# A change to a kernel

A Trainium2 kernel in raw Bass for eight cores. Each change is traced through the code before it is run; then its result is given, and at the end why.

## The inputs

From the reference program:

~~~python
kernel_name = 'mk_seq_preln_d1_jaxref_1024_7fe36c'
def setup_inputs(seed: int = 0):
    np.random.seed(seed)
    _w = jnp.asarray
    def _L0_attn_setup():
        import jax, jax.numpy as jnp
        import numpy as np
        C_EXP = 8.0
        key = jax.random.key(seed)
        k1, k2, k3, k4 = jax.random.split(key, 4)
        B, T, D = (8, 4096, 1024)
        x = jax.random.normal(k1, (B, T, D), dtype=jnp.float32)
        W_r = jax.random.normal(k2, (D, D), dtype=jnp.float32) * (1.0 / np.sqrt(D))
        W_i = jax.random.normal(k3, (D, D), dtype=jnp.float32) * (1.0 / np.sqrt(D))
        lambd = jax.random.normal(k4, (D,), dtype=jnp.float32)
        return {'x': x, 'W_r': W_r, 'W_i': W_i, 'lambd': lambd}
    _L0_attn_in = _L0_attn_setup()
    def _L0_ffn_setup():
        import jax, jax.numpy as jnp
        import numpy as np
        EPS = 1e-06
        LN_EPS = 1e-05
        def _absmean_core(W):
            gamma = jnp.mean(jnp.abs(W)) + EPS
            Ws = W / gamma
            Wq = jnp.sign(Ws) * jnp.minimum(jnp.round(jnp.abs(Ws)), 1.0)
            return (Wq, gamma)
        @jax.custom_vjp
        def absmean(W):
            return _absmean_core(W)[0]
        def _absmean_fwd(W):
            Wq, gamma = _absmean_core(W)
            return (Wq, gamma)
        def _absmean_bwd(gamma, g):
            return (g / gamma,)
        absmean.defvjp(_absmean_fwd, _absmean_bwd)
        def layernorm(x, w, b, eps=LN_EPS):
            mu = jnp.mean(x, axis=-1, keepdims=True)
            var = jnp.mean((x - mu) ** 2, axis=-1, keepdims=True)
            return (x - mu) * jax.lax.rsqrt(var + eps) * w + b
        key = jax.random.key(seed)
        k1, k2, k3 = jax.random.split(key, 3)
        d, h = (1024, 4096)
        B, T = (8, 2048)
        return {'x': jax.random.normal(k1, (B, T, d), jnp.float32), 'W_fc': jax.random.normal(k2, (h, d), jnp.float32), 'ln_w': jnp.ones((h,), jnp.float32), 'ln_b': jnp.zeros((h,), jnp.float32), 'W_proj': jax.random.normal(k3, (d, h), jnp.float32)}
    _L0_ffn_in = _L0_ffn_setup()
    _d = {
        "L0_attn_x": _L0_attn_in["x"],
        "L0_attn_W_r": _L0_attn_in["W_r"],
        "L0_attn_W_i": _L0_attn_in["W_i"],
        "L0_attn_lambd": _L0_attn_in["lambd"],
        "L0_ffn_W_fc": _L0_ffn_in["W_fc"],
        "L0_ffn_ln_w": _L0_ffn_in["ln_w"],
        "L0_ffn_ln_b": _L0_ffn_in["ln_b"],
        "L0_ffn_W_proj": _L0_ffn_in["W_proj"],
    }
    _x0 = _d["L0_attn_x"]
    _d["L0_attn_x"] = jax.random.normal(jax.random.fold_in(jax.random.key(seed), 1), (16, 2048, 1024), dtype=_x0.dtype)
    del _x0
    return _d
~~~

## The kernel

This version passes the check below.

~~~python
import numpy as np
import ml_dtypes
from contextlib import ExitStack
import concourse.bass as bass
import concourse.mybir as mybir
from concourse.bass_utils import run_bass_kernel_spmd
F32 = mybir.dt.float32
BF16 = mybir.dt.bfloat16
FP8 = mybir.dt.float8e4
I8 = mybir.dt.int8
AF = mybir.ActivationFunctionType
ALU = mybir.AluOpType
D = 1024
ND = 8
H = 4096
NH = 32
T = 512
NSUP = 8
EPS = 1e-5
QEPS = 1e-6
ENGS = ("sync", "tensor", "vector", "scalar", "gpsimd")
SEM_OF = {"tensor": "pe", "vector": "v", "scalar": "s", "gpsimd": "g"}
class Prog:
    def __init__(self, nc, es):
        self.nc = nc
        self.es = es
        self.queue = {e: [] for e in ENGS}
        self.handle = {}
        self.count = {}
        self.seen = {e: {} for e in ENGS}
        for name in SEM_OF.values():
            self.sem(name)
    def sem(self, name):
        self.handle[name] = self.es.enter_context(self.nc.semaphore(name))
        self.count[name] = 0
    def op(self, eng, fn):
        name = SEM_OF[eng]
        self.count[name] += 1
        h = self.handle[name]
        self.queue[eng].append(lambda E, fn=fn, h=h: fn(E).then_inc(h, 1))
        return (name, self.count[name])
    def quiet(self, eng, fn):
        self.queue[eng].append(fn)
    def dma(self, out, in_, name, eng="sync"):
        if name not in self.handle:
            self.sem(name)
        self.count[name] += 16
        h = self.handle[name]
        self.queue[eng].append(lambda E, o=out, i=in_, h=h: E.dma_start(o, i).then_inc(h, 16))
        return (name, self.count[name])
    def wait(self, eng, *toks):
        for tok in toks:
            if tok is None:
                continue
            name, v = tok
            assert 0 < v <= self.count[name], (name, v)
            if self.seen[eng].get(name, 0) >= v:
                continue
            self.seen[eng][name] = v
            h = self.handle[name]
            self.queue[eng].append(lambda E, h=h, v=v: E.wait_ge(h, v))
def build_nc():
    nc = bass.Bass("TRN2", target_bir_lowering=False, detect_race_conditions=True)
    es = ExitStack()
    p = Prog(nc, es)
    Xd = nc.dram_tensor("x", [NSUP, 128, ND * T], F32, kind="ExternalInput")
    WR = nc.dram_tensor("wr", [ND, 128, D], F32, kind="ExternalInput")
    WI = nc.dram_tensor("wi", [ND, 128, D], F32, kind="ExternalInput")
    WFC = nc.dram_tensor("wfc", [NH, 128, D], F32, kind="ExternalInput")
    WP = nc.dram_tensor("wp", [NH, 128, D], F32, kind="ExternalInput")
    LAM = nc.dram_tensor("lam", [128, ND], F32, kind="ExternalInput")
    LNW = nc.dram_tensor("lnw", [128, NH], F32, kind="ExternalInput")
    LNB = nc.dram_tensor("lnb", [128, NH], F32, kind="ExternalInput")
    Yd = nc.dram_tensor("y", [NSUP, 128, ND * T], F32, kind="ExternalOutput")
    sb = lambda name, shape, dt: es.enter_context(nc.sbuf_tensor(name, shape, dt))
    wr_q = sb("wr_q", [128, ND * D], BF16)
    wi_q = sb("wi_q", [128, ND * D], BF16)
    wfc_f = sb("wfc_f", [128, 8 * D], F32)
    wp_f = sb("wp_f", [128, 8 * D], F32)
    g_f = sb("g_f", [128, 8 * D], F32)
    xb = [sb("xb0", [128, ND * T], F32), sb("xb1", [128, ND * T], F32)]
    ln_f = [sb("ln0", [128, 2 * D], F32), sb("ln1", [128, 2 * D], F32)]
    t_a = sb("t_a", [128, 2 * T], F32)
    t_q = sb("t_q", [128, 2 * T], F32)
    rs_t = sb("rs_t", [128, T], F32)
    mb_t = sb("mb_t", [128, T], F32)
    r3_t = sb("r3_t", [128, 2 * T], F32)
    stx = sb("stx", [128, 2 * T], BF16)
    stq = sb("stq", [128, 2 * T], BF16)
    gsq_f = sb("gsq_f", [128, D], F32)
    tmp = sb("tmp", [128, 2 * T], F32)
    qi = sb("qi", [128, 2 * D], I8)
    ones_bf = sb("ones_bf", [128, 128], BF16)
    ones_f = sb("ones_f", [128, 128], F32)
    lam_pp = sb("lam_pp", [128, ND], F32)
    lnmc = sb("lnmc", [128, ND], F32)
    lnw_pp = sb("lnw_pp", [128, NH], F32)
    lnb_pp = sb("lnb_pp", [128, NH], F32)
    lnwb = sb("lnwb", [128, NH * 4], BF16)
    cw = sb("cw", [128, ND * 4], F32)
    cws = sb("cws", [128, ND * 2], F32)
    carry = sb("carry", [128, ND], F32)
    acc = sb("acc", [128, 2 * NH], F32)
    thr = sb("thr", [128, 4], F32)
    cst = sb("cst", [128, 2], F32)
    gp = es.enter_context(nc.psum_tensor("gp", [128, 4 * T], F32))
    yp = es.enter_context(nc.psum_tensor("yp", [128, 2 * T], F32))
    pY = [yp[:, 0:T], yp[:, T:2 * T]]
    pS = es.enter_context(nc.psum_tensor("pS", [128, T], F32))
    pQ = es.enter_context(nc.psum_tensor("pQ", [128, T], F32))
    wfc_q = wfc_f[:, :].bitcast(FP8)
    wp_q = wp_f[:, :].bitcast(FP8)
    gsq = gsq_f[:, :].bitcast(BF16)
    rs3_t = r3_t[:, 0:T]
    rm3_t = r3_t[:, T:2 * T]
    g_sb = g_f[:, :].bitcast(BF16)
    ln = [ln_f[0][:, :].bitcast(BF16), ln_f[1][:, :].bitcast(BF16)]
    ch = lambda buf, c: buf[:, c * T:(c + 1) * T]
    bank = lambda b: gp[:, b * T:(b + 1) * T]
    regions = {"F": wfc_f, "P": wp_f, "G": g_f, "X": xb[1], "A": ln_f[0], "L": ln_f[1], "Q": gsq_f, "R": r3_t}
    def place(name):
        n = int(name[1])
        return regions[name[0]][:, n * D:(n + 1) * D]
    pool_free = [[], [], [], []]
    y_free = [[], []]
    s_free = [[], []]
    x_tok = {}
    def load_x(k, c):
        x_tok[(k, c)] = p.dma(ch(xb[k % 2], c), Xd[k, :, c * T:(c + 1) * T], f"d_x{k % 2}{c}")
    def load_x_pair(k, c):
        tk = p.dma(xb[k % 2][:, c * T:(c + 2) * T], Xd[k, :, c * T:(c + 2) * T], f"d_x{k % 2}{c}")
        x_tok[(k, c)] = x_tok[(k, c + 1)] = tk
    for c in range(0, ND, 2):
        load_x_pair(0, c)
    t_lam = p.dma(lam_pp[:, :], LAM[:, :], "d_lam")
    t_lnw = p.dma(lnw_pp[:, :], LNW[:, :], "d_lnw")
    t_lnb = p.dma(lnb_pp[:, :], LNB[:, :], "d_lnb")
    wcast = {}
    p.wait("gpsimd", x_tok[(0, 2)])
    for e in range(ND):
        for key, dst, src in (("r", wr_q, WR), ("i", wi_q, WI)):
            wcast[(key, e)] = p.dma(dst[:, e * D:(e + 1) * D], src[e, :, :], f"d_w{key}{e}", "gpsimd")
    FC_PLACE = ("F0 G0 Q0 P0 F1 P1 P2 X0 F2 P3 X1 P4 F3 G1 X2 P5 "
                "F4 X3 P6 P7 F5 G2 L0 G3 F6 L1 R0 G4 F7 G5 G6 G7").split()
    fc_tile = {}
    p.wait("sync", wcast[("i", 4)])
    for h in range(NH):
        fc_tile[h] = p.dma(place(FC_PLACE[h]), WFC[h, :, :], "d_" + FC_PLACE[h])
    p.op("vector", lambda E: E.memset(cst[:, 0:1], EPS))
    p.op("vector", lambda E: E.memset(ones_bf[:, :], 1.0))
    tok_ones = p.op("vector", lambda E: E.memset(ones_f[:, :], 1.0 / 32))
    p.wait("vector", t_lnw, t_lnb)
    lnwb_v = lnwb[:, :].rearrange("p (c four) -> p c four", four=4)
    for j, src in ((0, lnw_pp), (2, lnb_pp)):
        tk = p.op("vector", lambda E, j=j, s=src: E.tensor_copy(lnwb_v[:, :, j], s[:, :]))
        p.wait("vector", tk)
        tok_lnwb = p.op("vector", lambda E, j=j, s=src: E.tensor_tensor(
            lnwb_v[:, :, j + 1], s[:, :], lnwb_v[:, :, j], ALU.subtract))
    p.wait("scalar", t_lam, tok_ones)
    tk = p.op("scalar", lambda E: E.activation(lnmc[:, :], lam_pp[:, :], AF.Exp, scale=-1.0))
    p.wait("scalar", tk)
    tk = p.op("scalar", lambda E: E.activation(lnmc[:, :], lnmc[:, :], AF.Ln, bias=1.0))
    p.wait("scalar", tk)
    tok_clam = p.op("scalar", lambda E: E.activation(lnmc[:, :], lnmc[:, :], AF.Ln, scale=8.0))
    st_use = [None, None]
    st_n = 0
    def stat_prep(k, c, x_ready, copy_on="scalar"):
        nonlocal st_n
        sl = st_n % 2
        st_n += 1
        buf = xb[k % 2]
        p.wait(copy_on, x_ready, st_use[sl])
        if copy_on == "vector":
            t1 = p.op("vector", lambda E: E.tensor_copy(ch(stx, sl), ch(buf, c)))
        else:
            t1 = p.op("scalar", lambda E: E.activation(ch(stx, sl), ch(buf, c), AF.Copy))
        p.wait("scalar", x_ready, st_use[sl])
        t2 = p.op("scalar", lambda E: E.activation(ch(stq, sl), ch(buf, c), AF.Square))
        return sl, t1, t2
    def stat_mm(prep, c, bS, bQ, free):
        sl, t1, t2 = prep
        p.wait("tensor", t1, t2, tok_ones)
        if c == 0:
            p.wait("tensor", *free[0], *free[1])
        p.quiet("tensor", lambda E: E.matmul(bS[:, :], ones_bf[:, :], ch(stx, sl), start=(c == 0), stop=(c == ND - 1)))
        st_use[sl] = p.op("tensor", lambda E: E.matmul(bQ[:, :], ones_bf[:, :], ch(stq, sl), start=(c == 0), stop=(c == ND - 1)))
        return st_use[sl]
    def rows_var(tok_stat, bS, bQ, free, n, RS, MB, old):
        p.wait("scalar", tok_stat, *old)
        p.op("scalar", lambda E: E.activation(MB[:, :], bS[:, :], AF.Copy, scale=-1.0 / n))
        ts = p.op("scalar", lambda E: E.activation(RS[:, :], bS[:, :], AF.Square, scale=1.0 / n))
        free[0] = [ts]
        p.wait("vector", tok_stat, ts)
        tv = p.op("vector", lambda E: E.scalar_tensor_tensor(RS[:, :], bQ[:, :], 1.0 / n, RS[:, :], ALU.mult, ALU.subtract))
        free[1] = [tv]
        return tv
    def rows_rs(tv, RS):
        p.wait("scalar", tv)
        tk = p.op("scalar", lambda E: E.activation(RS[:, :], RS[:, :], AF.Ln, bias=cst[:, 0:1]))
        p.wait("scalar", tk)
        return p.op("scalar", lambda E: E.activation(RS[:, :], RS[:, :], AF.Exp, scale=-0.5))
    def rows_a(tok_stat, bS, bQ, free, n, RS, MB, old):
        return rows_rs(rows_var(tok_stat, bS, bQ, free, n, RS, MB, old), RS)
    def table_for(func):
        p.quiet("scalar", lambda E: E.activation(cst[:, 1:2], cst[:, 0:1], func))
    def rows_b(tok_rs, RS, MB):
        p.wait("vector", tok_rs)
        tk = p.op("vector", lambda E: E.tensor_tensor(MB[:, :], MB[:, :], RS[:, :], ALU.mult))
        p.wait("vector", tk)
        return tk
    ln_tok = {}
    applied = []
    tmp_n = 0
    def tmp_slot():
        nonlocal tmp_n
        tmp_n += 1
        return tmp[:, (tmp_n % 2) * T:(tmp_n % 2 + 1) * T]
    def apply_ln(k, c, key):
        buf, out, tt = xb[k % 2], ln[k % 2], tmp_slot()
        p.wait("vector", x_tok[(k, c)])
        tk = p.op("vector", lambda E: E.tensor_tensor(tt, ch(buf, c), rs_t[:, :], ALU.mult))
        p.wait("vector", tk)
        tk = p.op("vector", lambda E: E.tensor_tensor(ch(out, c), tt, mb_t[:, :], ALU.add))
        ln_tok[(k, key, c)] = tk
        applied[:] = [tk]
        return tk
    mm_tok, a_tok, q_tok, l3_tok, qm_tok, e5_tok, x1_tok, scan_tok = {}, {}, {}, {}, {}, {}, {}, {}
    def gates_mm(k, e):
        q = e % 2
        p.wait("tensor", wcast[("i", e)])
        for half, wq in ((0, wr_q), (1, wi_q)):
            b = 2 * q + half
            p.wait("tensor", *pool_free[b])
            for d in range(ND):
                p.wait("tensor", ln_tok[(k, 1, d)])
                fn = lambda E, d=d, b=b, wq=wq: E.matmul(
                    bank(b), wq[:, e * D + d * 128:e * D + (d + 1) * 128], ch(ln[k % 2], d),
                    start=(d == 0), stop=(d == ND - 1))
                if half == 1 and d == ND - 1:
                    mm_tok[(k, e)] = p.op("tensor", fn)
                else:
                    p.quiet("tensor", fn)
    def gates_act_1(k, e):
        q = e % 2
        pair = gp[:, 2 * q * T:(2 * q + 2) * T]
        p.wait("scalar", mm_tok[(k, e)])
        return p.op("scalar", lambda E: E.activation(pair, pair, AF.Exp, scale=-1.0))
    def gates_act_2(k, e, tk):
        q = e % 2
        pair = gp[:, 2 * q * T:(2 * q + 2) * T]
        p.wait("scalar", tk)
        tk = p.op("scalar", lambda E: E.activation(pair, pair, AF.Ln, bias=1.0))
        p.wait("scalar", tk, tok_clam)
        if (k, e) in prev2:
            p.wait("scalar", scan_tok[prev2[(k, e)]])
        tk = p.op("scalar", lambda E: E.activation(ch(t_a, q), bank(2 * q), AF.Exp, scale=-1.0, bias=lnmc[:, e:e + 1]))
        pool_free[2 * q] = [tk]
        p.wait("scalar", tk)
        a_tok[(k, e)] = p.op("scalar", lambda E: E.activation(ch(t_a, q), ch(t_a, q), AF.Exp, scale=-1.0))
    def gates_q(k, e):
        q = e % 2
        p.wait("vector", a_tok[(k, e)])
        if (k, e) in prev2:
            p.wait("vector", x1_tok[prev2[(k, e)]])
        q_tok[(k, e)] = p.op("vector", lambda E: E.scalar_tensor_tensor(
            ch(t_q, q), ch(t_a, q), -1.0, ch(t_a, q), ALU.mult, ALU.mult))
    def gates_l3(k, e):
        q = e % 2
        p.wait("scalar", q_tok[(k, e)])
        l3_tok[(k, e)] = p.op("scalar", lambda E: E.activation(ch(t_q, q), ch(t_q, q), AF.Ln, bias=1.0))
    def gates_qm(k, e):
        q = e % 2
        p.wait("vector", l3_tok[(k, e)], mm_tok[(k, e)])
        qm_tok[(k, e)] = p.op("vector", lambda E: E.scalar_tensor_tensor(
            ch(t_q, q), ch(t_q, q), 0.5, bank(2 * q + 1), ALU.mult, ALU.subtract))
        pool_free[2 * q + 1] = [qm_tok[(k, e)]]
    def gates_e5(k, e):
        q = e % 2
        p.wait("scalar", qm_tok[(k, e)])
        e5_tok[(k, e)] = p.op("scalar", lambda E: E.activation(ch(t_q, q), ch(t_q, q), AF.Exp))
    def gates_scan(k, e):
        q = e % 2
        p.wait("vector", e5_tok[(k, e)])
        tk = p.op("vector", lambda E: E.tensor_tensor(ch(t_q, q), ch(t_q, q), ch(ln[k % 2], e), ALU.mult))
        p.wait("vector", tk)
        init = 0.0 if k % 4 == 0 else carry[:, e:e + 1]
        scan_tok[(k, e)] = p.op("vector", lambda E: E.tensor_tensor_scan(
            ch(t_q, q), ch(t_a, q), ch(t_q, q), init, ALU.mult, ALU.add))
    def gates_x1(k, e):
        q = e % 2
        buf = xb[k % 2]
        p.wait("vector", scan_tok[(k, e)])
        p.op("vector", lambda E: E.tensor_copy(carry[:, e:e + 1], t_q[:, q * T + T - 1:q * T + T]))
        x1_tok[(k, e)] = p.op("vector", lambda E: E.tensor_tensor(ch(buf, e), ch(buf, e), ch(t_q, q), ALU.add))
    order = [(k, e) for k in range(NSUP) for e in range(ND)]
    prev2 = {order[i]: order[i - 2] for i in range(2, len(order))}
    def gate_step(k, e, prep2, pe_fill=None, mid=None, copy_on="scalar"):
        gates_mm(k, e)
        if pe_fill:
            pe_fill()
        t1 = gates_act_1(k, e)
        if mid:
            mid()
        if e >= 1:
            gates_e5(k, e - 1)
        gates_act_2(k, e, t1)
        if e >= 1:
            gates_scan(k, e - 1)
        gates_q(k, e)
        if e >= 1:
            gates_x1(k, e - 1)
        if e >= 2:
            prep2[e - 2] = stat_prep(k, e - 2, x1_tok[(k, e - 2)], copy_on)
        gates_l3(k, e)
        gates_qm(k, e)
        if e >= 3:
            stat_mm(prep2[e - 3], e - 3, pS, pQ, s_free)
    def gate_tail(k, prep2, copy_on="scalar"):
        gates_e5(k, 7)
        prep2[6] = stat_prep(k, 6, x1_tok[(k, 6)], copy_on)
        gates_scan(k, 7)
        gates_x1(k, 7)
        prep2[7] = stat_prep(k, 7, x1_tok[(k, 7)], copy_on)
    def tail_stat(prep2, c):
        return stat_mm(prep2[c], c, pS, pQ, s_free)
    fc_tok, gelu_tok, gs_tok, sc_tok, st3_tok = {}, {}, {}, {}, {}
    wfc_ready = {}
    pend_tok = {}
    gsq_use = [None, None, None, None]
    gsq_first = []
    def fc_group(k, h):
        p.wait("tensor", wfc_ready.get(h) if k == 0 else None, *pool_free[h % 4])
        for d in range(ND):
            p.wait("tensor", ln_tok[(k, 2, d)])
            fn = lambda E, d=d: E.matmul(
                bank(h % 4), wfc_q[:, h * D + d * 128:h * D + (d + 1) * 128], ch(ln[k % 2], d),
                start=(d == 0), stop=(d == ND - 1))
            if d == ND - 1:
                fc_tok[(k, h)] = p.op("tensor", fn)
            else:
                p.quiet("tensor", fn)
    def gelu(k, h):
        p.wait("scalar", fc_tok[(k, h)], pend_tok.get((k - 1, ND - 1)))
        gelu_tok[(k, h)] = p.op("scalar", lambda E: E.activation(ch(g_sb, h), bank(h % 4), AF.Gelu))
        pool_free[h % 4] = [gelu_tok[(k, h)]]
    def gsquare(k, h):
        sl = h % 4
        p.wait("vector", gelu_tok[(k, h)], gsq_use[sl], *gsq_first)
        gs_tok[(k, h)] = p.op("vector", lambda E: E.tensor_tensor(ch(gsq, sl), ch(g_sb, h), ch(g_sb, h), ALU.mult))
    def stat3(k, b):
        p.wait("tensor", gs_tok[(k, 4 * b + 3)])
        if b == 0:
            p.wait("tensor", *s_free[0], *s_free[1])
        for out, src in ((pS, lambda j: ch(g_sb, 4 * b + j)), (pQ, lambda j: ch(gsq, j))):
            for j in range(4):
                fn = lambda E, out=out, j=j, m=src(j): E.matmul(
                    out[32 * j:32 * j + 32, :], ones_bf[:, 0:32], m, start=(b == 0), stop=(b == NH // 4 - 1))
                if out is pQ and j == 3:
                    tk = p.op("tensor", fn)
                else:
                    p.quiet("tensor", fn)
        for j in range(4):
            gsq_use[j] = tk
            st3_tok[(k, 4 * b + j)] = tk
    def sums3_out(k, old):
        p.wait("scalar", st3_tok[(k, NH - 1)], *old)
        ts = p.op("scalar", lambda E: E.activation(rs3_t[:, :], pS[:, :], AF.Copy))
        p.wait("vector", st3_tok[(k, NH - 1)], *old)
        tv = p.op("vector", lambda E: E.tensor_copy(rm3_t[:, :], pQ[:, :]))
        return ts, tv
    def sums3_mm(toks):
        p.wait("tensor", *toks)
        p.quiet("tensor", lambda E: E.matmul(pS[:, :], ones_f[:, :], rs3_t[:, :], start=True, stop=True))
        return p.op("tensor", lambda E: E.matmul(pQ[:, :], ones_f[:, :], rm3_t[:, :], start=True, stop=True))
    def rows3(tok):
        rs3 = rows_a(tok, pS, pQ, s_free, H, rs3_t, rm3_t, [])
        rows_b(rs3, rs3_t, rm3_t)
    def gscale(k, h):
        p.wait("vector", st3_tok[(k, h)])
        sc_tok[(k, h)] = p.op("vector", lambda E: E.tensor_scalar_mul(ch(g_sb, h), ch(g_sb, h), lnw_pp[:, h:h + 1]))
    def apply_halves(k, key):
        out = []
        for c in range(ND):
            st = {}
            def first(c=c, st=st):
                st["tt"] = tmp_slot()
                p.wait("vector", x_tok[(k, c)], *ln_first.get((k, c // 4), []))
                st["tk"] = p.op("vector", lambda E: E.tensor_tensor(st["tt"], ch(xb[k % 2], c), rs_t[:, :], ALU.mult))
            def second(c=c, st=st):
                p.wait("vector", st["tk"])
                tk = p.op("vector", lambda E: E.tensor_tensor(ch(ln[k % 2], c), st["tt"], mb_t[:, :], ALU.add))
                ln_tok[(k, key, c)] = tk
                applied[:] = [tk]
            out += [first, second]
        return out
    ln_first = {}
    PREP_AT = {0: 0, 1: 1, 3: 2, 4: 3, 6: 4, 7: 5, 9: 6, 10: 7}
    def feed(k, ln1_next, before_gelu=None, late=0):
        prep1 = {}
        rows1 = var1 = None
        fill = []
        for h in range(NH):
            if h == 0:
                table_for(AF.Gelu)
            fc_group(k, h)
            if h >= 4 and h % 4 == 0:
                stat3(k, h // 4 - 1)
            if before_gelu:
                before_gelu(h)
            gelu(k, h)
            gsquare(k, h)
            if h >= 4:
                gscale(k, h - 4)
            if ln1_next is not None:
                n = h - late
                if n in PREP_AT:
                    c = PREP_AT[n]
                    prep1[c] = stat_prep(ln1_next, c, x_tok[(ln1_next, c)])
                if n - 2 in PREP_AT:
                    c = PREP_AT[n - 2]
                    tok_st1 = stat_mm(prep1[c], c, pY[0], pY[1], y_free)
                if n == 13:
                    var1 = rows_var(tok_st1, pY[0], pY[1], y_free, D, rs_t, mb_t, applied)
                if n == 15:
                    rows1 = rows_rs(var1, rs_t)
                if n == 16:
                    rows_b(rows1, rs_t, mb_t)
                    fill = apply_halves(ln1_next, 1)
                for _ in range(-(-len(fill) // (NH - h))):
                    fill.pop(0)()
        assert not fill
    def feed_rest(k):
        stat3(k, NH // 4 - 1)
        for h in range(NH - 4, NH):
            gscale(k, h)
    y_tok, evac_tok, store_tok, cw_tok = {}, {}, {}, {}
    wp_ready = {}
    def y_part(k, d, kh0, kh1):
        b = d % 2
        if kh0 == 0:
            p.wait("tensor", *y_free[b])
            if k == 0:
                p.wait("tensor", *[wp_ready[i] for i in range(4 * d, 4 * d + 4)])
        for kh in range(kh0, kh1):
            p.wait("tensor", sc_tok[(k, kh)])
            fn = lambda E, kh=kh: E.matmul(
                pY[b][:, :], wp_q[:, (d * NH + kh) * 128:(d * NH + kh + 1) * 128], ch(g_sb, kh),
                start=(kh == 0), stop=(kh == NH - 1))
            if kh == NH - 1:
                y_tok[(k, d)] = p.op("tensor", fn)
                pend_tok[(k, d)] = y_tok[(k, d)]
            else:
                p.quiet("tensor", fn)
    def y_group(k, d):
        y_part(k, d, 0, NH)
    def evac(k, d):
        b = d % 2
        buf, tt = xb[k % 2], tmp_slot()
        p.wait("vector", y_tok[(k, d)])
        tk = p.op("vector", lambda E: E.tensor_tensor(tt, pY[b][:, :], rs3_t[:, :], ALU.mult))
        y_free[b] = [tk]
        p.wait("vector", tk, cw_tok[d])
        tk = p.op("vector", lambda E: E.scalar_tensor_tensor(tt, rm3_t[:, :], cws[:, 2 * d:2 * d + 1], tt, ALU.mult, ALU.add))
        p.wait("vector", tk)
        evac_tok[(k, d)] = p.op("vector", lambda E: E.scalar_tensor_tensor(
            ch(buf, d), tt, cws[:, 2 * d + 1:2 * d + 2], ch(buf, d), ALU.add, ALU.add))
        p.wait("sync", evac_tok[(k, d)])
        store_tok[(k, d)] = p.dma(Yd[k, :, d * T:(d + 1) * T], ch(buf, d), f"d_y{d}")
        if k + 2 < NSUP:
            if d >= 1:
                p.wait("sync", store_tok[(k, d - 1)])
                load_x(k + 2, d - 1)
            if d == ND - 1:
                p.wait("sync", store_tok[(k, d)])
                load_x(k + 2, d)
    def total_to_inv(col0, col):
        p.wait("tensor", *y_free[0], tok_ones)
        tg = p.op("tensor", lambda E: E.matmul(pY[0][:, 0:NH], ones_f[:, :], acc[:, col0:col0 + NH], start=True, stop=True))
        p.wait("vector", tg)
        tk = p.op("vector", lambda E: E.tensor_reduce(thr[:, col:col + 1], pY[0][:, 0:NH], mybir.AxisListType.X, ALU.add))
        y_free[0] = [tk]
        p.wait("vector", tk)
        tk = p.op("vector", lambda E: E.tensor_scalar(thr[:, col:col + 1], thr[:, col:col + 1], 32.0 / (H * D), QEPS, ALU.mult, ALU.add))
        p.wait("vector", tk)
        return p.op("vector", lambda E: E.reciprocal(thr[:, col + 1:col + 2], thr[:, col:col + 1]))
    def abs_act(src, tok_in, col, out):
        p.wait("scalar", tok_in)
        return p.op("scalar", lambda E: E.activation(out, src, AF.Abs, accum_out=acc[:, col:col + 1]))
    def abs_dve(src, tok_in, col):
        p.wait("vector", tok_in)
        return p.op("vector", lambda E: E.tensor_reduce(acc[:, col:col + 1], src, mybir.AxisListType.X, ALU.add,
                                                        apply_absolute_value=True))
    qi_use = [None, None]
    qi_n = 0
    def quant(eng, src, tok_in, tok_inv, col, dst, dst_free):
        nonlocal qi_n
        sl = qi_n % 2
        qi_n += 1
        q8 = qi[:, sl * D:(sl + 1) * D]
        inv = thr[:, col + 1:col + 2]
        p.wait(eng, tok_in, tok_inv, qi_use[sl])
        if eng == "vector":
            ta = p.op("vector", lambda E: E.tensor_scalar_mul(q8, src, inv))
        else:
            ta = p.op("scalar", lambda E: E.activation(q8, src, AF.Copy, scale=inv))
        p.wait("vector", ta, *dst_free)
        tb = p.op("vector", lambda E: E.tensor_scalar(dst, q8, 1.0, -1.0, ALU.min, ALU.max, saturate=False))
        qi_use[sl] = tb
        return ta, tb
    for c in range(ND):
        pr = stat_prep(0, c, x_tok[(0, c)], "vector")
        tk = stat_mm(pr, c, pY[0], pY[1], y_free)
    p.wait("scalar", t_lam, tok_ones)
    tl = p.op("scalar", lambda E: E.activation(lnmc[:, :], lam_pp[:, :], AF.Exp, scale=-1.0))
    p.wait("scalar", tl)
    tl = p.op("scalar", lambda E: E.activation(lnmc[:, :], lnmc[:, :], AF.Ln, bias=1.0))
    p.wait("scalar", tl)
    tok_clam = p.op("scalar", lambda E: E.activation(lnmc[:, :], lnmc[:, :], AF.Ln, scale=8.0))
    r1 = rows_a(tk, pY[0], pY[1], y_free, D, rs_t, mb_t, applied)
    rows_b(r1, rs_t, mb_t)
    for c in range(ND):
        apply_ln(0, c, 1)
    fc_abs = {}
    def fc_abs_dve(h):
        fc_abs[h] = abs_dve(place(FC_PLACE[h]), fc_tile[h], h)
    act_abs = []
    def fc_abs_act(h, junk):
        if len(act_abs) >= 2:
            p.wait("scalar", act_abs[-2])
        fc_abs[h] = abs_act(place(FC_PLACE[h]), fc_tile[h], h, junk)
        act_abs.append(fc_abs[h])
    DURING_GATES = {3: ((0,), (1,)), 4: ((2, 3), (4,)), 5: ((5, 6), (7,)), 6: ((8, 9), (10,)), 7: ((11, 12), (13,))}
    prep2 = {}
    for e in range(ND):
        gate_step(0, e, prep2, copy_on="vector")
        if e in DURING_GATES:
            on_dve, on_act = DURING_GATES[e]
            for h in on_dve:
                fc_abs_dve(h)
            for h in on_act:
                if not act_abs:
                    p.wait("scalar", *y_free[0], *y_free[1])
                if act_abs:
                    p.wait("scalar", act_abs[-1])
                fc_abs_act(h, yp[:, :])
    tail_stat(prep2, 5)
    gate_tail(0, prep2, "vector")
    tail_stat(prep2, 6)
    st2 = tail_stat(prep2, 7)
    p.wait("scalar", act_abs[-1])
    fc_abs_act(14, yp[:, :])
    y_free[0] = y_free[1] = [fc_abs[14]]
    v2 = rows_var(st2, pS, pQ, s_free, D, rs_t, mb_t, applied)
    r2 = rows_rs(v2, rs_t)
    rows_b(r2, rs_t, mb_t)
    for c in range(ND):
        apply_ln(0, c, 2)
    p.wait("scalar", x1_tok[(0, 7)])
    for h in range(15, 28):
        fc_abs_act(h, (t_a, t_q)[h % 2][:, :])
    p.wait("scalar", fc_abs[26], fc_abs[27])
    for h in range(28, NH):
        fc_abs_dve(h)
    p.wait("tensor", fc_abs[27], fc_abs[NH - 1])
    tok_inv_fc = total_to_inv(0, 0)
    wp_in, wp_abs = {}, {}
    p_order = [int(z[1]) for z in FC_PLACE if z[0] == "P"]
    wp_seq = [(8 + n, p_order[n % 8]) for n in range(24)] + [(i, i) for i in p_order]
    p_done = {}
    wp_next = 0
    def wp_load():
        nonlocal wp_next
        while wp_next < NH and wp_seq[wp_next][1] in p_done:
            i, s = wp_seq[wp_next]
            p.wait("sync", p_done.pop(s))
            wp_in[i] = p.dma(place(f"P{s}"), WP[i, :, :], f"d_P{s}")
            wp_next += 1
    wp_n = 0
    def wp_abs_next():
        nonlocal wp_n
        i, s = wp_seq[wp_n]
        src = place(f"P{s}")
        if i >= 8 and wp_n % 3 != 2:
            wp_abs[i] = abs_act(src, wp_in[i], NH + i, src)
        else:
            wp_abs[i] = abs_dve(src, wp_in[i], NH + i)
        p_done[s] = wp_abs[i]
        wp_n += 1
        wp_load()
    fc_a = {}
    def fc_quant(h):
        eng = "vector" if h % 4 == 3 else "scalar"
        z = FC_PLACE[h]
        fc_a[z], wfc_ready[h] = quant(eng, place(z), fc_tile[h], tok_inv_fc, 0, wfc_q[:, h * D:(h + 1) * D], [])
        if z[0] == "X":
            p.wait("sync", fc_a[z])
            load_x_pair(1, 2 * int(z[1]))
        if z[0] == "P":
            p_done[int(z[1])] = fc_a[z]
            wp_load()
    def feed0_gelu(h):
        if h < 14:
            fc_quant(4 + 2 * h)
            fc_quant(5 + 2 * h)
        if h % 4 == 0:
            p.wait("scalar", fc_a[f"G{h // 4}"])
        if h == 16:
            ln_first[(1, 0)] = [fc_a["L0"]]
            ln_first[(1, 1)] = [fc_a["L1"]]
        while wp_n < NH and wp_n in wp_in_order() and h >= 5 + 0.85 * wp_n:
            wp_abs_next()
    def wp_in_order():
        return range(wp_next)
    for h in range(4):
        fc_quant(h)
    gsq_first[:] = [fc_a["Q0"]]
    feed(0, 1, before_gelu=feed0_gelu, late=5)
    while wp_n < NH:
        wp_abs_next()
    wp_src = {i: (place(f"P{i}"), wp_in[i]) for i in range(8)}
    slot_of = {}
    rot = [f"P{s}" for s in range(2, 8)] + ["A0", "A1", "Q0"]
    used_at = {"A0": -3, "A1": -2, "Q0": -1}
    for i in range(8, NH):
        ok = [z for z in rot if z[0] != "P" or 4 * int(z[1]) > i]
        z = min(ok, key=lambda z: (used_at.get(z, int(z[1]))))
        slot_of[i] = z
        used_at[z] = 100 + i
    slot_read = {"A0": [fc_tok[(0, NH - 1)]], "A1": [fc_tok[(0, NH - 1)]]}
    wp_a = {}
    pending = list(range(8, NH))
    def wp_reload(i):
        z = slot_of[i]
        p.wait("sync", *slot_read[z])
        wp_src[i] = (place(z), p.dma(place(z), WP[i, :, :], "d_" + z))
    def slot_ready(i):
        z = slot_of[i]
        users = ([int(z[1])] if z[0] == "P" else []) + [j for j in range(8, i) if slot_of[j] == z]
        return z in slot_read and all(u in wp_a for u in users)
    def wp_reloads():
        while pending and slot_ready(pending[0]):
            wp_reload(pending.pop(0))
    def wp_quant(i):
        src, tok_in = wp_src[i]
        eng = "vector" if i % 4 == 3 else "scalar"
        wp_a[i], wp_ready[i] = quant(eng, src, tok_in, tok_inv_p[0], 2, wp_q[:, i * D:(i + 1) * D],
                                     slot_read.get(f"P{i // 4}", []) if i // 4 != i else [])
        slot_read[f"P{i}" if i < 8 else slot_of[i]] = [wp_a[i]]
        wp_reloads()
    def cw_mm(d):
        b = d % 2
        p.wait("tensor", *[wp_ready[i] for i in range(4 * d, 4 * d + 4)], tok_lnwb, *y_free[b])
        for kh in range(NH):
            fn = lambda E, kh=kh: E.matmul(
                pY[b][:, 0:4], wp_q[:, (d * NH + kh) * 128:(d * NH + kh + 1) * 128], lnwb[:, 4 * kh:4 * kh + 4],
                start=(kh == 0), stop=(kh == NH - 1))
            if kh == NH - 1:
                tk = p.op("tensor", fn)
            else:
                p.quiet("tensor", fn)
        return tk
    def cw_out(d, tk):
        b = d % 2
        p.wait("vector", tk)
        tk = p.op("vector", lambda E: E.tensor_copy(cw[:, 4 * d:4 * d + 4], pY[b][:, 0:4]))
        y_free[b] = [tk]
        p.wait("vector", tk)
        v = cw[:, 4 * d:4 * d + 4].rearrange("p (a two) -> p a two", two=2)
        cw_tok[d] = p.op("vector", lambda E: E.tensor_tensor(cws[:, 2 * d:2 * d + 2], v[:, :, 0], v[:, :, 1], ALU.add))
    tok_inv_p = []
    def weights_step(n):
        if n == 0:
            slot_read["Q0"] = [st3_tok[(0, NH - 1)]]
            wp_reloads()
        for i in range(4 * n, 4 * n + 4):
            wp_quant(i)
    def half(k, n):
        y_part(k, n // 2, n % 2 * 16, n % 2 * 16 + 16)
    def gates_with_projection(k):
        prep2 = {}
        out3 = {}
        def fill_0():
            feed_rest(k - 1)
        def mid_0():
            out3["toks"] = sums3_out(k - 1, [evac_tok[(k - 2, ND - 1)]])
        def fill_1():
            out3["mm"] = sums3_mm(out3["toks"])
            half(k - 1, 0)
        def mid_1():
            rows3(out3["mm"])
        table_for(AF.Exp)
        gate_step(k, 0, prep2, fill_0, mid_0)
        gate_step(k, 1, prep2, fill_1, mid_1)
        for e in range(2, ND):
            gate_step(k, e, prep2, lambda: half(k - 1, e - 1))
            if e in (3, 5, 7):
                evac(k - 1, (e - 3) // 2)
        half(k - 1, 7)
        return prep2
    def gates_with_weights():
        prep2 = {}
        out3 = {}
        def fill_0():
            feed_rest(0)
            p.wait("tensor", *[wp_abs[i] for i, s in wp_seq])
            tok_inv_p.append(total_to_inv(NH, 2))
        def mid_0():
            out3["toks"] = sums3_out(0, [fc_a["R0"]])
            weights_step(0)
        def fill_1():
            out3["mm"] = sums3_mm(out3["toks"])
            out3["cw"] = cw_mm(0)
        def mid_1():
            rows3(out3["mm"])
            weights_step(1)
        table_for(AF.Exp)
        gate_step(1, 0, prep2, fill_0, mid_0)
        gate_step(1, 1, prep2, fill_1, mid_1)
        cw_out(0, out3["cw"])
        for e in range(2, ND):
            def fill():
                half(0, e - 2)
                if e % 2 == 1:
                    out3["cw"] = cw_mm((e - 1) // 2)
            gate_step(1, e, prep2, fill, lambda: weights_step(e))
            if e % 2 == 1:
                cw_out((e - 1) // 2, out3["cw"])
            if e in (4, 6):
                evac(0, (e - 4) // 2)
        half(0, 6)
        half(0, 7)
        evac(0, 2)
        cw_out(4, cw_mm(4))
        return prep2
    for k in range(1, NSUP):
        prep2 = gates_with_projection(k) if k > 1 else gates_with_weights()
        tail_stat(prep2, 5)
        gate_tail(k, prep2)
        y_part(k - 1, 4, 0, 9)
        evac(k - 1, 3)
        tail_stat(prep2, 6)
        y_part(k - 1, 4, 9, 20)
        if k == 1:
            cw_out(5, cw_mm(5))
        st2 = tail_stat(prep2, 7)
        y_part(k - 1, 4, 20, NH)
        r2 = rows_a(st2, pS, pQ, s_free, D, rs_t, mb_t, applied)
        y_part(k - 1, 5, 0, 16)
        evac(k - 1, 4)
        if k == 1:
            cw_out(6, cw_mm(6))
        y_part(k - 1, 5, 16, NH)
        rows_b(r2, rs_t, mb_t)
        for c in range(5):
            apply_ln(k, c, 2)
        y_group(k - 1, 6)
        evac(k - 1, 5)
        if k == 1:
            cw_out(7, cw_mm(7))
            p.wait("vector", *slot_read["A0"], *slot_read["A1"])
            gsq_first[:] = slot_read["Q0"]
        for c in range(5, ND):
            apply_ln(k, c, 2)
        y_group(k - 1, 7)
        evac(k - 1, 6)
        evac(k - 1, 7)
        feed(k, k + 1 if k + 1 < NSUP else None)
    k = NSUP - 1
    table_for(AF.Exp)
    y_part(k, 0, 0, 16)
    feed_rest(k)
    out3 = sums3_out(k, [evac_tok[(k - 1, ND - 1)]])
    y_part(k, 0, 16, NH)
    rows3(sums3_mm(out3))
    for d in range(1, ND):
        y_group(k, d)
        evac(k, d - 1)
    evac(k, ND - 1)
    for d in range(ND):
        p.wait("sync", store_tok[(NSUP - 1, d)])
    with nc.Block() as blk:
        @blk.sync
        def _(E):
            for f in p.queue["sync"]:
                f(E)
        @blk.tensor
        def _(E):
            for f in p.queue["tensor"]:
                f(E)
        @blk.vector
        def _(E):
            for f in p.queue["vector"]:
                f(E)
        @blk.scalar
        def _(E):
            for f in p.queue["scalar"]:
                f(E)
        @blk.gpsimd
        def _(E):
            for f in p.queue["gpsimd"]:
                f(E)
    es.close()
    return nc
_NC_CACHE = None
def kernel(L0_attn_x, L0_attn_W_r, L0_attn_W_i, L0_attn_lambd,
           L0_ffn_W_fc, L0_ffn_ln_w, L0_ffn_ln_b, L0_ffn_W_proj):
    global _NC_CACHE
    f32 = lambda a: np.asarray(a, dtype=np.float32)
    x = f32(L0_attn_x).reshape(16, 4, T, ND, 128).transpose(0, 1, 4, 3, 2)
    x = np.ascontiguousarray(x).reshape(16 * 4, 128, ND * T)
    tiles = lambda w, m, c: np.ascontiguousarray(
        f32(w).reshape(m, 128, c, 128).transpose(0, 3, 2, 1))
    wr = tiles(L0_attn_W_r, ND, ND).reshape(ND, 128, D)
    wi = tiles(L0_attn_W_i, ND, ND).reshape(ND, 128, D)
    wfc = tiles(L0_ffn_W_fc, NH, ND).reshape(NH, 128, D)
    wp = tiles(L0_ffn_W_proj, ND, NH).reshape(ND, 128, 4, 8, 128).transpose(0, 2, 1, 3, 4)
    wp = np.ascontiguousarray(wp).reshape(NH, 128, D)
    lam = np.ascontiguousarray(f32(L0_attn_lambd).reshape(ND, 128).T)
    lnw = np.ascontiguousarray(f32(L0_ffn_ln_w).reshape(NH, 128).T)
    lnb = np.ascontiguousarray(f32(L0_ffn_ln_b).reshape(NH, 128).T)
    if _NC_CACHE is None:
        _NC_CACHE = build_nc()
    nc = _NC_CACHE
    in_maps = []
    for c in range(8):
        in_maps.append({
            "x": np.ascontiguousarray(x[NSUP * c:NSUP * (c + 1)]),
            "wr": wr, "wi": wi, "wfc": wfc, "wp": wp,
            "lam": lam, "lnw": lnw, "lnb": lnb,
        })
    res = run_bass_kernel_spmd(nc, in_maps, core_ids=list(range(8)))
    y = np.concatenate([np.asarray(res.results[c]["y"]) for c in range(8)], axis=0)
    y = y.reshape(16, 4, 128, ND, T).transpose(0, 1, 4, 3, 2).reshape(16, 4 * T, D)
    return np.ascontiguousarray(y, dtype=np.float32)
~~~

## The check

Each version is built for the chip and then run in the instruction-level simulator with its race detector on. The run must end, and the outputs must be finite and agree with the reference within bounds. A version can fail by a data race, a semaphore race, a deadlock, NaN or inf, wrong values, a read of memory that it has not written, or a refusal by the build. The simulator fills memory that was never written with NaN and refuses most reads of bytes that still belong to an earlier tile.

## Change 1, to the kernel above

~~~diff
--- before.py
+++ after.py
@@ -185,6 +185,29 @@
         p.quiet("tensor", lambda E: E.matmul(bS[:, :], ones_bf[:, :], ch(stx, sl), start=(c == 0), stop=(c == ND - 1)))
         st_use[sl] = p.op("tensor", lambda E: E.matmul(bQ[:, :], ones_bf[:, :], ch(stq, sl), start=(c == 0), stop=(c == ND - 1)))
         return st_use[sl]
+    def stat_pair(preps, c, buf, free):
+        p.wait("tensor", *preps[c][1:], *preps[c + 1][1:], tok_ones)
+        if c == 0:
+            p.wait("tensor", *free[0])
+        for first, src in ((0, stx), (64, stq)):
+            for j in range(2):
+                sl = preps[c + j][0]
+                fn = lambda E, first=first, src=src, j=j, sl=sl: E.matmul(
+                    buf[first + 32 * j:first + 32 * j + 32, :], ones_bf[:, 0:32], ch(src, sl),
+                    start=(c == 0), stop=(c == ND - 2))
+                if first and j:
+                    tk = p.op("tensor", fn)
+                else:
+                    p.quiet("tensor", fn)
+        st_use[0] = st_use[1] = tk
+        return tk
+    def sums_out(tok_stat, buf, dst, old):
+        p.wait("scalar", tok_stat, *old)
+        return p.op("scalar", lambda E: E.activation(dst[:, :], buf[:, :], AF.Copy))
+    def sums_mm(tok, src, bS, bQ, free):
+        p.wait("tensor", tok, *free[1])
+        p.quiet("tensor", lambda E: E.matmul(bS[:, :], ones_f[0:64, :], src[0:64, :], start=True, stop=True))
+        return p.op("tensor", lambda E: E.matmul(bQ[:, :], ones_f[64:128, :], src[64:128, :], start=True, stop=True))
     def rows_var(tok_stat, bS, bQ, free, n, RS, MB, old):
         p.wait("scalar", tok_stat, *old)
         p.op("scalar", lambda E: E.activation(MB[:, :], bS[:, :], AF.Copy, scale=-1.0 / n))
@@ -313,16 +336,14 @@
             prep2[e - 2] = stat_prep(k, e - 2, x1_tok[(k, e - 2)], copy_on)
         gates_l3(k, e)
         gates_qm(k, e)
-        if e >= 3:
-            stat_mm(prep2[e - 3], e - 3, pS, pQ, s_free)
+        if e in (4, 6):
+            stat_pair(prep2, e - 4, pS, s_free)
     def gate_tail(k, prep2, copy_on="scalar"):
         gates_e5(k, 7)
         prep2[6] = stat_prep(k, 6, x1_tok[(k, 6)], copy_on)
         gates_scan(k, 7)
         gates_x1(k, 7)
         prep2[7] = stat_prep(k, 7, x1_tok[(k, 7)], copy_on)
-    def tail_stat(prep2, c):
-        return stat_mm(prep2[c], c, pS, pQ, s_free)
     fc_tok, gelu_tok, gs_tok, sc_tok, st3_tok = {}, {}, {}, {}, {}
     wfc_ready = {}
     pend_tok = {}
@@ -351,27 +372,20 @@
         p.wait("tensor", gs_tok[(k, 4 * b + 3)])
         if b == 0:
             p.wait("tensor", *s_free[0], *s_free[1])
-        for out, src in ((pS, lambda j: ch(g_sb, 4 * b + j)), (pQ, lambda j: ch(gsq, j))):
-            for j in range(4):
-                fn = lambda E, out=out, j=j, m=src(j): E.matmul(
-                    out[32 * j:32 * j + 32, :], ones_bf[:, 0:32], m, start=(b == 0), stop=(b == NH // 4 - 1))
-                if out is pQ and j == 3:
-                    tk = p.op("tensor", fn)
-                else:
-                    p.quiet("tensor", fn)
+        for n in (0, 2):
+            for first, src in ((0, lambda j: ch(g_sb, 4 * b + j)), (64, lambda j: ch(gsq, j))):
+                for j in (n, n + 1):
+                    at = first + 32 * (j - n)
+                    fn = lambda E, at=at, j=j, m=src(j): E.matmul(
+                        pS[at:at + 32, :], ones_bf[:, 0:32], m,
+                        start=(b == 0 and j < 2), stop=(b == NH // 4 - 1 and j >= 2))
+                    if first and j == 3:
+                        tk = p.op("tensor", fn)
+                    else:
+                        p.quiet("tensor", fn)
         for j in range(4):
             gsq_use[j] = tk
             st3_tok[(k, 4 * b + j)] = tk
-    def sums3_out(k, old):
-        p.wait("scalar", st3_tok[(k, NH - 1)], *old)
-        ts = p.op("scalar", lambda E: E.activation(rs3_t[:, :], pS[:, :], AF.Copy))
-        p.wait("vector", st3_tok[(k, NH - 1)], *old)
-        tv = p.op("vector", lambda E: E.tensor_copy(rm3_t[:, :], pQ[:, :]))
-        return ts, tv
-    def sums3_mm(toks):
-        p.wait("tensor", *toks)
-        p.quiet("tensor", lambda E: E.matmul(pS[:, :], ones_f[:, :], rs3_t[:, :], start=True, stop=True))
-        return p.op("tensor", lambda E: E.matmul(pQ[:, :], ones_f[:, :], rm3_t[:, :], start=True, stop=True))
     def rows3(tok):
         rs3 = rows_a(tok, pS, pQ, s_free, H, rs3_t, rm3_t, [])
         rows_b(rs3, rs3_t, rm3_t)
@@ -394,10 +408,9 @@
             out += [first, second]
         return out
     ln_first = {}
-    PREP_AT = {0: 0, 1: 1, 3: 2, 4: 3, 6: 4, 7: 5, 9: 6, 10: 7}
     def feed(k, ln1_next, before_gelu=None, late=0):
         prep1 = {}
-        rows1 = var1 = None
+        rows1 = None
         fill = []
         for h in range(NH):
             if h == 0:
@@ -413,21 +426,24 @@
                 gscale(k, h - 4)
             if ln1_next is not None:
                 n = h - late
-                if n in PREP_AT:
-                    c = PREP_AT[n]
-                    prep1[c] = stat_prep(ln1_next, c, x_tok[(ln1_next, c)])
-                if n - 2 in PREP_AT:
-                    c = PREP_AT[n - 2]
-                    tok_st1 = stat_mm(prep1[c], c, pY[0], pY[1], y_free)
+                if n in (2, 4, 6, 8):
+                    tok_st1 = stat_pair(prep1, n - 2, pY[0], y_free)
+                if 0 <= n < ND:
+                    prep1[n] = stat_prep(ln1_next, n, x_tok[(ln1_next, n)])
+                if n == 9:
+                    rows1 = sums_out(tok_st1, pY[0], rs_t, applied)
+                if n == 10:
+                    rows1 = sums_mm(rows1, rs_t, pY[0], pY[1], y_free)
+                if n == 11:
+                    rows1 = rows_var(rows1, pY[0], pY[1], y_free, D, rs_t, mb_t, applied)
                 if n == 13:
-                    var1 = rows_var(tok_st1, pY[0], pY[1], y_free, D, rs_t, mb_t, applied)
-                if n == 15:
-                    rows1 = rows_rs(var1, rs_t)
-                if n == 16:
+                    rows1 = rows_rs(rows1, rs_t)
+                if n == 14:
                     rows_b(rows1, rs_t, mb_t)
                     fill = apply_halves(ln1_next, 1)
-                for _ in range(-(-len(fill) // (NH - h))):
-                    fill.pop(0)()
+                if n > 14 and fill:
+                    for _ in range(-(-len(fill) // (NH - 1 - h))):
+                        fill.pop(0)()
         assert not fill
     def feed_rest(k):
         stat3(k, NH // 4 - 1)
@@ -543,10 +559,10 @@
                 if act_abs:
                     p.wait("scalar", act_abs[-1])
                 fc_abs_act(h, yp[:, :])
-    tail_stat(prep2, 5)
+    stat_pair(prep2, 4, pS, s_free)
     gate_tail(0, prep2, "vector")
-    tail_stat(prep2, 6)
-    st2 = tail_stat(prep2, 7)
+    st2 = sums_out(stat_pair(prep2, 6, pS, s_free), pS, rs_t, applied)
+    st2 = sums_mm(st2, rs_t, pS, pQ, s_free)
     p.wait("scalar", act_abs[-1])
     fc_abs_act(14, yp[:, :])
     y_free[0] = y_free[1] = [fc_abs[14]]
@@ -647,26 +663,29 @@
                                      slot_read.get(f"P{i // 4}", []) if i // 4 != i else [])
         slot_read[f"P{i}" if i < 8 else slot_of[i]] = [wp_a[i]]
         wp_reloads()
-    def cw_mm(d):
-        b = d % 2
-        p.wait("tensor", *[wp_ready[i] for i in range(4 * d, 4 * d + 4)], tok_lnwb, *y_free[b])
-        for kh in range(NH):
-            fn = lambda E, kh=kh: E.matmul(
-                pY[b][:, 0:4], wp_q[:, (d * NH + kh) * 128:(d * NH + kh + 1) * 128], lnwb[:, 4 * kh:4 * kh + 4],
-                start=(kh == 0), stop=(kh == NH - 1))
-            if kh == NH - 1:
-                tk = p.op("tensor", fn)
-            else:
-                p.quiet("tensor", fn)
+    def cw_mm(*ds):
+        if ds[0] == 0:
+            p.wait("tensor", *s_free[1])
+        for d in ds:
+            p.wait("tensor", *[wp_ready[i] for i in range(4 * d, 4 * d + 4)], tok_lnwb)
+            for kh in range(NH):
+                fn = lambda E, d=d, kh=kh: E.matmul(
+                    pQ[:, 4 * d:4 * d + 4], wp_q[:, (d * NH + kh) * 128:(d * NH + kh + 1) * 128], lnwb[:, 4 * kh:4 * kh + 4],
+                    start=(kh == 0), stop=(kh == NH - 1))
+                if kh == NH - 1:
+                    tk = p.op("tensor", fn)
+                else:
+                    p.quiet("tensor", fn)
         return tk
-    def cw_out(d, tk):
-        b = d % 2
+    def cw_out(tk, d0, d1):
         p.wait("vector", tk)
-        tk = p.op("vector", lambda E: E.tensor_copy(cw[:, 4 * d:4 * d + 4], pY[b][:, 0:4]))
-        y_free[b] = [tk]
+        tk = p.op("vector", lambda E: E.tensor_copy(cw[:, 4 * d0:4 * d1], pQ[:, 4 * d0:4 * d1]))
+        s_free[1] = [tk]
         p.wait("vector", tk)
-        v = cw[:, 4 * d:4 * d + 4].rearrange("p (a two) -> p a two", two=2)
-        cw_tok[d] = p.op("vector", lambda E: E.tensor_tensor(cws[:, 2 * d:2 * d + 2], v[:, :, 0], v[:, :, 1], ALU.add))
+        v = cw[:, 4 * d0:4 * d1].rearrange("p (a two) -> p a two", two=2)
+        tk = p.op("vector", lambda E: E.tensor_tensor(cws[:, 2 * d0:2 * d1], v[:, :, 0], v[:, :, 1], ALU.add))
+        for d in range(d0, d1):
+            cw_tok[d] = tk
     tok_inv_p = []
     def weights_step(n):
         if n == 0:
@@ -682,9 +701,9 @@
         def fill_0():
             feed_rest(k - 1)
         def mid_0():
-            out3["toks"] = sums3_out(k - 1, [evac_tok[(k - 2, ND - 1)]])
+            out3["toks"] = sums_out(st3_tok[(k - 1, NH - 1)], pS, rs3_t, [evac_tok[(k - 2, ND - 1)]])
         def fill_1():
-            out3["mm"] = sums3_mm(out3["toks"])
+            out3["mm"] = sums_mm(out3["toks"], rs3_t, pS, pQ, s_free)
             half(k - 1, 0)
         def mid_1():
             rows3(out3["mm"])
@@ -705,50 +724,42 @@
             p.wait("tensor", *[wp_abs[i] for i, s in wp_seq])
             tok_inv_p.append(total_to_inv(NH, 2))
         def mid_0():
-            out3["toks"] = sums3_out(0, [fc_a["R0"]])
+            out3["toks"] = sums_out(st3_tok[(0, NH - 1)], pS, rs3_t, [fc_a["R0"]])
             weights_step(0)
         def fill_1():
-            out3["mm"] = sums3_mm(out3["toks"])
-            out3["cw"] = cw_mm(0)
+            out3["mm"] = sums_mm(out3["toks"], rs3_t, pS, pQ, s_free)
         def mid_1():
             rows3(out3["mm"])
             weights_step(1)
         table_for(AF.Exp)
         gate_step(1, 0, prep2, fill_0, mid_0)
         gate_step(1, 1, prep2, fill_1, mid_1)
-        cw_out(0, out3["cw"])
         for e in range(2, ND):
             def fill():
                 half(0, e - 2)
-                if e % 2 == 1:
-                    out3["cw"] = cw_mm((e - 1) // 2)
+                out3["cw"] = cw_mm(e - 2)
             gate_step(1, e, prep2, fill, lambda: weights_step(e))
-            if e % 2 == 1:
-                cw_out((e - 1) // 2, out3["cw"])
+            cw_out(out3["cw"], e - 2, e - 1)
             if e in (4, 6):
                 evac(0, (e - 4) // 2)
         half(0, 6)
         half(0, 7)
         evac(0, 2)
-        cw_out(4, cw_mm(4))
+        cw_out(cw_mm(6, 7), 6, 8)
         return prep2
     for k in range(1, NSUP):
         prep2 = gates_with_projection(k) if k > 1 else gates_with_weights()
-        tail_stat(prep2, 5)
+        stat_pair(prep2, 4, pS, s_free)
         gate_tail(k, prep2)
         y_part(k - 1, 4, 0, 9)
         evac(k - 1, 3)
-        tail_stat(prep2, 6)
-        y_part(k - 1, 4, 9, 20)
-        if k == 1:
-            cw_out(5, cw_mm(5))
-        st2 = tail_stat(prep2, 7)
-        y_part(k - 1, 4, 20, NH)
+        y_part(k - 1, 4, 9, 26)
+        st2 = sums_out(stat_pair(prep2, 6, pS, s_free), pS, rs_t, applied)
+        y_part(k - 1, 4, 26, NH)
+        st2 = sums_mm(st2, rs_t, pS, pQ, s_free)
         r2 = rows_a(st2, pS, pQ, s_free, D, rs_t, mb_t, applied)
         y_part(k - 1, 5, 0, 16)
         evac(k - 1, 4)
-        if k == 1:
-            cw_out(6, cw_mm(6))
         y_part(k - 1, 5, 16, NH)
         rows_b(r2, rs_t, mb_t)
         for c in range(5):
@@ -756,7 +767,6 @@
         y_group(k - 1, 6)
         evac(k - 1, 5)
         if k == 1:
-            cw_out(7, cw_mm(7))
             p.wait("vector", *slot_read["A0"], *slot_read["A1"])
             gsq_first[:] = slot_read["Q0"]
         for c in range(5, ND):
@@ -769,9 +779,9 @@
     table_for(AF.Exp)
     y_part(k, 0, 0, 16)
     feed_rest(k)
-    out3 = sums3_out(k, [evac_tok[(k - 1, ND - 1)]])
+    out3 = sums_out(st3_tok[(k, NH - 1)], pS, rs3_t, [evac_tok[(k - 1, ND - 1)]])
     y_part(k, 0, 16, NH)
-    rows3(sums3_mm(out3))
+    rows3(sums_mm(out3, rs3_t, pS, pQ, s_free))
     for d in range(1, ND):
         y_group(k, d)
         evac(k, d - 1)
~~~

### Trace

1. Hunks in order.
 - New `stat_pair`: four 32-row matmuls of two chunks into one bank, sums at partitions 0/32 and squares at 64/96. It reads both slots of `stx`/`stq` and sets both `st_use` entries.
 - New `sums_out`: bank to an SBUF row buffer. New `sums_mm`: two K=64 fp32 matmuls back into bS and bQ.
 - `gate_step`: `stat_mm` at e>=3 becomes `stat_pair` at e in (4, 6). `tail_stat` is removed.
 - `stat3`: everything goes into `pS`, two chunks per partition group; `sums3_*` are removed.
 - `feed`: a new schedule on `pY[0]`, with `rs_t` as staging.
 - The k=0 tail uses the pair form.
 - `cw_mm`/`cw_out` move from `pY` to columns 4d of `pQ`.
 - The main loop and the end use the new helpers.

2. Arithmetic of the pair form. Rows 0-31 hold the sum of even chunks and rows 32-63 that of odd chunks; `ones_f` is 1/32. The K=64 product gives (32·even + 32·odd)/32, the full sum. Squares behave the same on rows 64-127. `stat3` with n=0,2 puts j=0,2 at the first quadrant and j=1,3 at the second. `start` falls on j<2 at b==0, so each quadrant is cleared once, and the Trainium skill's PSUM page keeps `has_written` per quadrant and column. Values are right if the operands are.

3. Operand legality. Starts 0/32/64/96 with M=32 match column tiles; `ones_f[64:128,:]` pairs with `src[64:128,:]`, both starting at partition 64. `rs_t` and `rs3_t` have 128 rows and T columns. Nothing for the build to refuse appears here.

4. `sums_out`/`sums_mm` hazards. `sums_out` waits `tok_stat` and `old`; for `rs_t`, `old` is `applied`, the last DVE reader. `sums_mm` waits the copy's token before overwriting bS, and `free[1]` before overwriting bQ. `rows_var` then waits the second matmul before Square overwrites RS. The staging buffer is covered on each side.

5. Slots of `stat_prep` under the new `gate_step`. `sl = st_n % 2`, and `stx`, `stq` remain `[128, 2 * T]`, two slots. The prelude makes 8 preps, so in k=0 gates chunk 0 uses slot 0, chunk 1 slot 1, chunk 2 slot 0. Does a pair get read before its slots are reused?
 - e=2: `prep2[0]`, slot 0, waiting `st_use[0]`, the prelude's chunk 6.
 - e=3: `prep2[1]`, slot 1, waiting the prelude's chunk 7. No stat matmul is queued now, where the old code ran `stat_mm` for chunk 0.
 - e=4: `prep2[e - 2] = stat_prep(k, e - 2, ...)` runs first, for chunk 2 in slot 0. `p.wait(copy_on, x_ready, st_use[sl])` still sees the prelude token, because `stat_pair(prep2, 0, ...)` is queued further down in the same call.
 So the chunk 2 write to slot 0 has no wait on the matmuls that read chunk 0 from it.

6. Is there an incidental order? `stat_pair` waits `*preps[0][1:]`, `*preps[1][1:]`: tokens before those of chunk 2, so PE does not wait for the later write. Conversely, the vector copy for chunk 2 waits x1 of (0,2) and the old slot token. PE reaches the pair after `gates_mm(0,4)`, whose `pool_free` waits concern e=2's bank reads. DVE reaches the chunk 2 copy after `gates_q(0,4)`, which waits for `a_tok[(0,4)]`, hence for `gates_mm(0,4)`, but the pair lies behind that on PE. No semaphore connects the pair to the write in either direction. PE reads of `ch(stx, 0)` and the DVE write, and `ch(stq, 0)` and ScalarE's Square, are unordered.

7. A middle and the last trip. At e=6, chunk 4's prep goes into slot 0 with `st_use[0]` naming the first pair, while `stat_pair(prep2, 2)` is queued after it; the same fault. Pair 4 comes after the loop and before `gate_tail` writes chunks 6 and 7, and pair 6 after that, so those two are ordered.

8. `feed`. At n=2 `stat_pair(prep1, 0)` precedes `prep1[2]`, so the prep waits the new `st_use`. The last pair at n=8 has chunks 6 and 7. With late=5, n=14 is h=19, and pops from h=20 to 30 finish with divisor 1; at h=31 `fill` is empty, so no division by zero. This order is the one `gate_step` lacks.

9. `cw_mm` on `pQ`. Only `ds[0] == 0` waits `s_free[1]`. `cw_mm(1)` in `gate_step(1,3)` waits `wp_ready[4..7]`, queued on DVE before `cw_out(0)`, and `gates_mm(1,3)` waits at most `qm_tok[(1,1)]`. So PE may write columns 4-7 of `pQ` while DVE copies columns 0-3 of the same bank. The Trainium skill says same-bank, same-quadrant access by two engines collides even at disjoint columns. A second possible conflict, later in the run.
 Token availability: `evac(0,0)` at e=4 needs `cw_tok[0]`, set at e=2; `evac(0,2)` needs `cw_tok[2]`, set at e=4. No missing key.

10. Weighing. The build meets nothing illegal and no cyclic wait appears. The slot overwrite occurs in the first gate phase, in code every core runs: the two accesses are unordered on every schedule, so a race detector has both sides in hand. Sums from a wrong chunk would follow as finite wrong values, but later. The `pQ` conflict points the same way. Forecast: a data race on `stx`/`stq` slot 0 in k=0.

Verdict before the run: it fails with a data race (chance of passing: 3 in 100).

### Result

The version failed with a data race.

~~~text
RaceCondition: Single-core race (core 0)
WRITE(stq) without proper synchronization with prior op READ(stq) which is PE instruction #99, but this WRITE is only synchronized with PE instructions through #96.
Prior Instruction I-573 :  PE Matmult out=[dt.float32@pS_set+32768:[[512, 32], [1, 512]]] in=[dt.bfloat16@stq_set:[[1024, 128], [1, 512]], dt.bfloat16@ones_bf_set:[[128, 128], [1, 32]]] start_tensor_calc=True stop_tensor_calc=False tile_size=(128, 32) tile_position=(0, 64) 
Current Instruction I-10281 : ACT Activation out=[dt.bfloat16@stq_set:[[1024, 128], [1, 512]]] in=[dt.float32@xb0_set+1024:[[4096, 128], [1, 512]], 0, 1, 0] func=ActivationFunctionType.Square  update:S[s]++1
~~~

## Trying a fix

Steps 5 and 6 name it: PE #99 is the pair's first square matmul, three after `gates_mm(0, 4)`'s last, #96; I-10281 squares chunk 2 into that slot. The pair must precede that prep, as in `feed`. Step 9's unwaited `pQ` read is cured in `cw_mm`.

~~~diff
--- before.py
+++ after.py
@@ -333,10 +333,10 @@
         if e >= 1:
             gates_x1(k, e - 1)
+        if e in (4, 6):
+            stat_pair(prep2, e - 4, pS, s_free)
         if e >= 2:
             prep2[e - 2] = stat_prep(k, e - 2, x1_tok[(k, e - 2)], copy_on)
         gates_l3(k, e)
         gates_qm(k, e)
-        if e in (4, 6):
-            stat_pair(prep2, e - 4, pS, s_free)
     def gate_tail(k, prep2, copy_on="scalar"):
         gates_e5(k, 7)
@@ -665,6 +665,5 @@
         wp_reloads()
     def cw_mm(*ds):
-        if ds[0] == 0:
-            p.wait("tensor", *s_free[1])
+        p.wait("tensor", *s_free[1])
         for d in ds:
             p.wait("tensor", *[wp_ready[i] for i in range(4 * d, 4 * d + 4)], tok_lnwb)
~~~

At e=4 and e=6 both preps of the pair are already queued, so the moved call finds its keys and renews `st_use` before chunk 2 or 4 is prepared. Each `cw_mm` now waits for the preceding `pQ` read. Every wait names an increment queued earlier, so no cycle arises. No buffer grows. The remaining risk is a fault in the staging of sums or the K=64 matmuls, which the first race could have hidden; their waits appear complete. Chance of passing: 90 in 100.

The patched version passed the check.

The pass bears out the slot order: each refill now waits for the pair that read the slot. The patch cures that fault and keeps the pairing; PE gives up writing `pQ` while DVE still copies the previous columns. Both hunks ran together, so the pass does not show that the check needed the `cw_mm` wait; that hunk rests on the bank rule. The patched version was not run on a chip.

## Why change 1 failed

A wait on the PE count guards a slot against the matmuls up to the one whose token is recorded when the wait is queued; `p.wait` copies the value in `st_use[sl]` at that moment. In the passing kernel `stat_mm` for chunk 0 ran at e=3 and set `st_use[0]` before chunk 2's prep.

The Trainium skill's overview agrees that engines order only through semaphores. On a chip nothing orders the two either; for k>=1 projection matmuls stand before the pair, so an overwrite before the read is possible (not run).

The trace in hindsight. The forecast was right. Steps 5 and 6 decided it and hold: the stale `st_use[0]` at e=4, and no semaphore between the pair and the slot 0 write. The result settles the slot 0 doubt at k=0; the e=6 repeat in step 7 was not shown by a run, though the same lines make it.

Step 9's second fault, PE writing `pQ` while DVE copies from it, stands in the code, but no run shows it. The patched version lacks it: `p.wait("tensor", *s_free[1])` now stands at the head of each `cw_mm` call.

To carry over. When matmuls that read rotating slots are batched into pairs, check for every refill of a slot that the matmul reading its old contents is already queued, so that the recorded token names that matmul or a later one on PE and not an older one, or that another wait orders the refill after the read.
